# A change to a kernel

A Trainium2 kernel in raw Bass. Each change is traced through the code before it is run; then its result is given, and at the end why.

## The inputs

From the reference program:

~~~python
kernel_name = 'mk_perceiver_d2_seqx_r4_6875f8'
~~~

The reference program's inputs, by name, type and shape:

~~~text
x: float32 [2, 256, 256]
ctx_1024: float32 [2, 4096, 256]
L0_xattn_Wq: float32 [256, 512]
L0_xattn_Wk: float32 [256, 512]
L0_xattn_Wv: float32 [256, 512]
L0_xattn_Wo: float32 [512, 256]
L0_xattn_bo: float32 [256]
L0_attn_wq: float32 [256, 256]
L0_attn_wk: float32 [256, 256]
L0_attn_wv: float32 [256, 256]
L0_attn_wgq: float32 [256, 128]
L0_attn_wgk: float32 [256, 128]
L0_attn_wgv: float32 [256, 128]
L0_attn_r_out_w: float32 [128, 256]
L0_attn_gate_local_w: float32 [16, 16]
L0_attn_gate_remote_w: float32 [16, 16]
L0_attn_w_out: float32 [256, 256]
L0_ffn_gate_w: float32 [256, 8]
L0_ffn_w1: float32 [8, 256, 1024]
L0_ffn_b1: float32 [8, 1024]
L0_ffn_w2: float32 [8, 1024, 256]
L0_ffn_b2: float32 [8, 256]
L1_xattn_wq: float32 [256, 256]
L1_xattn_bq: float32 [256]
L1_xattn_wk: float32 [256, 256]
L1_xattn_bk: float32 [256]
L1_xattn_wv: float32 [256, 256]
L1_xattn_bv: float32 [256]
L1_xattn_wo: float32 [256, 256]
L1_xattn_bo: float32 [256]
L1_attn_w: float32 [256]
L1_attn_u: float32 [256]
L1_attn_mix_k: float32 [256]
L1_attn_mix_v: float32 [256]
L1_attn_mix_r: float32 [256]
L1_attn_Wk: float32 [256, 256]
L1_attn_Wv: float32 [256, 256]
L1_attn_Wr: float32 [256, 256]
L1_attn_Wo: float32 [256, 256]
L1_ffn_Wr: float32 [8, 256]
L1_ffn_W1: float32 [8, 256, 1024]
L1_ffn_W2: float32 [8, 1024, 256]
~~~

## The kernel

This version passes the check below. Parts that the changes do not touch are left out, as marked.

~~~python
import numpy as np
import concourse.bass as bass
from concourse import mybir
from contextlib import ExitStack
F32 = mybir.dt.float32
BF16 = mybir.dt.bfloat16
F32R = mybir.dt.float32r
U32 = mybir.dt.uint32
ALU = mybir.AluOpType
ACT = mybir.ActivationFunctionType
AX = mybir.AxisListType
B, S, D = 2, 256, 256
TOK = B * S
TT = TOK // 128
CTX = 4096
CHUNK = 512
NCH = CTX // CHUNK
KT = CHUNK // 128
# ... lines 19 to 21 left out
BLOCK_ENGINES = 4
UNITS = 4
CHUNKS = UNITS * NCH
# ... lines 25 to 34 stand in the diff
        def sb(name, shape, dt=F32):
            return ctx.enter_context(nc.sbuf_tensor(name, shape, dt))
        def sem(name):
            return ctx.enter_context(nc.semaphore(name))
# ... lines 39 to 54 left out
        def at(name, start, shape, dt=F32):
            return nc.alloc_sbuf_tensor_at(name, [128, *shape], dt, offset=base + 4 * start)
        arena = at("arena", 0, [20480])[:]
        q_hi, q_hh, q_lm = (at(f"q_{part}", 20480 + 4096 * n, [16, S], F32R) for n, part in enumerate(("hi", "hh", "lm")))
        c_hi, c_lo = (at(f"c_{part}", 32768 + 1024 * n, [2, CHUNK], F32R) for n, part in enumerate(("hi", "lo")))
        w_split = at("w_split", 34816, [4, 1024], F32R)
        wk_hi, wk_lo, wv_hi, wv_lo = (w_split[:, n, :].rearrange("p (f n) -> p f n", f=2) for n in range(4))
        c_in = at("c_in", 38912, [KT, D])
        qT = at("qT", 39936, [4, TOK])
        V = at("V", 41984, [KT, 512])
        P = at("P", 44032, [4, 1024])
        xn, xnT = P[:, 0, :].rearrange("p (t d) -> p t d", t=TT), P[:, 1, :].rearrange("p (f t) -> p f t", f=2)
        k0 = at("k0", 0, [LAG, HPU0, CHUNK], F32R)
        v0 = at("v0", 18432, [LAG, KT, 256])
# ... lines 69 to 81 stand in the diff
        qm1 = at("qm1", 22144, [HPU1, S], F32R)
        qs1 = at("qs1", 24192, [2, HPU1, S], F32R)
        den1 = at("den1", 28288, [2, S])
        mx1 = at("mx1", 28800, [2, NCH, 16])
        oT1 = at("oT1", 29056, [4, TOK])
        wout1 = at("wout1", 31104, [4, D])
        qT1 = at("qT1", 39936, [2, TOK])
        nat1 = at("nat1", 40960, [3, 2, 256])
        wo_nat = at("wo_nat", 42496, [2, 256])
# ... lines 91 to 96 stand in the diff
        stage_done = sem("stage_done")
        const_ready = sem("const_ready")
# ... lines 99 to 110 left out
            def n(self, key, count):
                return count + self.base[key]
# ... lines 113 to 116 left out
                ahead[e].append(sems[k])
            return Phase(sems, {k: int(k in looped) for k in sems})
# ... lines 119 to 126 stand in the diff
        cross_sems = phase("x", CROSS)
        a0 = Phase(cross_sems, {k: 0 for k in total0})
        a1 = Phase(cross_sems, total0)
        ln_counts = dict(var=1, std=1, xn=TT, tr=1, xT=2)
        ln_sems = {k: sem(f"ln_{k}") for k in ln_counts}
        LN = [Phase(ln_sems, {k: n * total for k, total in ln_counts.items()}) for n in range(6)]
        ring = (bank[0], bank[2], bank[3])
# ... lines 134 to 141 stand in the diff
            return 2 * (NCH * (u // 2) + i)
        def done0(t, use):
            kind, n = use[0], int(use[1:] or 0)
            if kind == "d":
# ... lines 146 to 171 stand in the diff
            place, done = place_of(a, t, use), done0 if a is a0 else done1
            earlier = uses_of(a, t)[:uses_of(a, t).index(use)]
# ... lines 174 to 180 left out
        program = ctx.enter_context(nc.Block())
        def stage_end(eng, n):
            eng.drain().then_inc(stage_done, 1)
            eng.wait_ge(stage_done, BLOCK_ENGINES * n)
# ... lines 185 to 273 left out
        xn_hi, xn_lo = (c[:].rearrange("p a n -> p (a n)").rearrange("p (t d) -> p t d", t=TT) for c in (c_hi, c_lo))
# ... lines 275 to 278 left out
        hT = [h.rearrange("p (m s) -> p m s", m=FM) for h in (c_in[:, :, :].rearrange("p a t -> p (a t)"), P[:, 1, :])]
        yS = V[:, :, :].rearrange("p a t -> p (a t)").rearrange("p (e d) -> p e d", e=E)
        iota_s = P[:, 2, :]
        before = P[:, 3, 0:128]
        @program.sync
# ... lines 284 to 297 stand in the diff
                        sp.wait_ge(a["kl"], a.n("kl", 2 * g + 2))
                    if g:
                        sp.wait_ge(a["s"], a.n("s", 4 * (g - 1) + h + 1))
                    sp.dma_start(w0[0:64, h, :].bitcast(F32), k0[rows, g % LAG, h, :].bitcast(F32)).then_inc(a[f"st{h}"], 16)
                context(0)
                for n, w in ((1, "Wk"), (0, "Wq"), (2, "Wv")):
# ... lines 304 to 324 stand in the diff
                        sp.dma_start(bias[:, 2 * n + f:2 * n + f + 1],
                                     ins[f"L1_xattn_{w}"][128 * f:128 * f + 128].rearrange("(p a) -> p a", a=1)).then_inc(set1["bias"], 16)
                sp.wait_ge(set1["pad"], 1)
                for k in range(4):
                    for j in range(4):
                        h = 4 * k + j
# ... lines 331 to 346 stand in the diff
                    sp.dma_start(la_wqkv[:, n], ins[f"L0_attn_{w}"].rearrange("(f p) n -> p f n", p=128)).then_inc(la["w"], 16)
                for n, w in enumerate(("wgq", "wgk", "wgv")):
                    sp.dma_start(la_wg[:, n], ins[f"L0_attn_{w}"].rearrange("(f p) n -> p f n", p=128)).then_inc(la["w"], 16)
                sp.dma_start(la_rout, ins["L0_attn_r_out_w"]).then_inc(la["w"], 16)
                sp.dma_start(la_wout, ins["L0_attn_w_out"].rearrange("(f p) n -> p f n", p=128)).then_inc(la["w"], 16)
                for n, w in enumerate(("gate_local_w", "gate_remote_w")):
                    for f in range(2):
                        sp.dma_start(la_gcol[:, f, n:n + 1],
                                     ins[f"L0_attn_{w}"][8 * f:8 * f + 8, :].rearrange("h (d a) -> (h d) a", a=1)).then_inc(la["w"], 16)
            def dense_mixture():
                stage_free(2)
                sp.dma_start(gate_w, ins["L0_ffn_gate_w"].rearrange("(f p) e -> p f e", p=128)).then_inc(gm["w"], 16)
                sp.dma_start(b2sb, ins["L0_ffn_b2"]).then_inc(gm["w"], 16)
                sp.dma_start(b1n, ins["L0_ffn_b1"].rearrange("e (m p) -> (e m) p", p=128)).then_inc(gm["w"], 16)
                w1d = ins["L0_ffn_w1"].rearrange("e (f p) n -> e p f n", p=128)
# ... lines 362 to 447 left out
                            pool.tensor_tensor(sum0[:, h, :], low, high, ALU.add).then_inc(a["acc"], 2)
                        else:
                            pool.wait_ge(a["acc"], a.n("acc", count - 4))
                            pool.tensor_tensor(sum0[:, h, :], sum0[:, h, :], low, ALU.add).then_inc(a["acc"], 1)
                            pool.wait_ge(a["acc"], a.n("acc", count + 1))
                            pool.tensor_tensor(sum0[:, h, :], sum0[:, h, :], high, ALU.add).then_inc(a["acc"], 1)
# ... lines 454 to 523 left out
        def _(act):
# ... lines 525 to 533 left out
            def turned(n):
                ln = LN[n]
                act.wait_ge(ln["tr"], ln.n("tr", 1))
                act.activation(xnT[:, 0, :], bank[0][:], ACT.Copy).then_inc(ln["xT"], 1)
# ... lines 538 to 551 stand in the diff
                act.wait_ge(set0["wv"], 16)
                act.activation(wv_hi, raw0[:, 2, :, :], ACT.Copy).then_inc(set0["w0"], 1)
            def cross0():
                a = a0
                def weights_of(u):
                    return unit_of(u)[1]
                def scaled_queries(j):
                    b, n = divmod(j, 4)
                    act.wait_ge(set0["qp"], j + 1)
                    act.activation(qT[:, n, S * b:S * b + S], query_bank(j), ACT.Copy, scale=64 ** -0.5).then_inc(set0["q"], 1)
                def queries(u, h):
                    b, half = unit_of(u)
                    rows = slice(64 * (h % 2), 64 * (h % 2) + 64)
# ... lines 565 to 567 left out
                    for dst in (slice(0, 64), slice(64, 128)):
                        act.activation(qh0[dst, u % 3, h, :], qT[rows, 2 * half + h // 2, S * b:S * b + S], ACT.Copy).then_inc(a["qh"], 1)
                def weights(g, h):
                    act.wait_ge(a["s"], a.n("s", 4 * g + h + 1))
                    if g:
                        act.wait_ge(a["av"], a.n("av", 2 * (g - 1) + h // 2 + 1))
# ... lines 574 to 594 left out
                def mixed(u):
                    b, half = unit_of(u)
# ... lines 597 to 599 left out
                def sums(u):
# ... lines 601 to 603 left out
                    act.activation(den0[:], bank[0][:].rearrange("p (n q) -> p n q", n=2), ACT.Copy).then_inc(a["dc"], 1)
                for t in range(STEPS):
# ... lines 606 to 624 left out
                    if g >= 0 and g % NCH == NCH - 1:
                        mixed(g // NCH)
# ... lines 627 to 635 stand in the diff
            def weights1():
                for n in range(3):
                    act.wait_ge(set1["wT"], n + 1)
                    pt = score[n // 2][:, 512 * (n % 2):512 * (n % 2) + 512]
                    if n == 2:
                        act.activation(wqT1[:], pt.rearrange("p (f n) -> p f n", f=2), ACT.Copy).then_inc(set1["wTc"], 1)
# ... lines 642 to 649 stand in the diff
                def weights(g, n):
                    index = 8 * g + n
                    act.wait_ge(a["s"], a.n("s", index + 1))
                    if index >= PRING:
                        act.wait_ge(a["av"], a.n("av", index - PRING + 1))
                    act.activation(P1[:, index % PRING, :], score[n % 2][:], ACT.Exp).then_inc(a["p"], 1)
                def keys(g):
                    half = unit_of(g // NCH)[1]
                    act.wait_ge(a["kp"], a.n("kp", g + 1))
                    act.activation(ef1[:, g % LAG, 0, :], bank_of(a, g, "k0")[:], ACT.Identity, bias=bias[:, 2 + half:3 + half]).then_inc(a["kh"], 1)
                def values(u, i, n):
                    count = values1(u, i) + n + 1
                    act.wait_ge(a["vp"], a.n("vp", count))
                    act.activation(v1[:, (NCH * (u // 2) + i) % VRING, 2 * n:2 * n + 2, :, 0:16],
                                   bank_of(a, NCH * u + i, f"v{n}")[:].rearrange("p (k h d) -> p k h d", k=2, h=16), ACT.Copy).then_inc(a["v"], 1)
                def shift_row(u):
                    if u:
                        act.wait_ge(a["md"], a.n("md", 16 * u))
                    act.wait_ge(a["mt"], a.n("mt", u + 1))
                    act.activation(shift[0:16, :], score[1][0:16, 0:128], ACT.Copy).then_inc(a["mr"], 1)
                    act.wait_ge(a["mr"], a.n("mr", u + 1))
                    act.dma_start(qs1[96:97, u % 2, :, :].rearrange("a h q -> a (h q)").bitcast(F32), shift[0:16, :].bitcast(F32)).then_inc(a["md"], 16)
                def mixed(u):
                    b, half = unit_of(u)
                    act.wait_ge(a["av"], a.n("av", 8 * NCH * (u + 1)))
                    act.activation(oT1[:, 2 * half:2 * half + 2, S * b:S * b + S], mix[:].rearrange("p (n q) -> p n q", n=2),
                                   ACT.Copy).then_inc(a["ob"], 1)
                def sums(u):
# ... lines 678 to 680 left out
                    act.activation(den1[:], score[1][:, 0:512].rearrange("p (n q) -> p n q", n=2), ACT.Copy).then_inc(a["dc"], 1)
                for t in range(STEPS):
                    g = t - LAG
                    u, i = divmod(t, NCH)
                    if g < 0:
                        keys(t)
# ... lines 687 to 695 stand in the diff
                    if g and g % NCH == 0:
# ... lines 697 to 704 stand in the diff
                        mixed(g // NCH)
                    if t < CHUNKS and u % 2 == 0:
# ... lines 707 to 712 left out
            def local_attention():
                act.wait_ge(la["gt"], 2)
                act.activation(la_gate, bank[2][:, 0:128].rearrange("p (t h) -> p t h", t=TT), ACT.Sigmoid).then_inc(la["g"], 1)
                for t in range(TT):
# ... lines 717 to 723 left out
                    for n in range(1, la_quads[t], 2):
                        act.wait_ge(la["tr"], quads + n + 1)
                        dst = la_LPT if n == la_quads[t] - 1 else la_PT[:, 512 * n:512 * n + 512]
                        act.activation(dst, bank[2 + n % 2][:], ACT.Copy).then_inc(la["pta"], 1)
# ... lines 728 to 802 left out
        def _(pe):
            mm = nc.tensor.matmul
            def layer_norm(n):
                ln = LN[n]
                pe.wait_ge(ln["xn"], ln.n("xn", TT))
                for f in range(2):
# ... lines 809 to 818 stand in the diff
            def place_free(a, t, use):
                before_it = freed(a, t, use)
                if before_it:
                    pe.wait_ge(a[before_it[0]], a.n(*before_it))
                return bank_of(a, t, use)
            def three(dst, pairs):
                for n, (l, r) in enumerate(pairs):
                    last = mm(dst, l, r, start=(n == 0), stop=(n == len(pairs) - 1))
                return last
            def project(dst, cols_of_k, hi, lo, wk):
                (k_hi, k_lo), cols = wk, cols_of_k
                return three(dst, [(w[:, f, cols], v[:, f, :]) for f in range(2) for w, v in ((k_hi, hi), (k_hi, lo), (k_lo, hi))])
            def project_values(dst, k, hi, lo, cols):
                keys = slice(128 * k, 128 * k + 128)
                return three(dst, [(v[:, f, keys], w[:, f, cols]) for f in range(2) for v, w in ((hi, wv_hi), (hi, wv_lo), (lo, wv_hi))])
            def clear_mix(a, u):
                if u:
                    pe.wait_ge(a["ob"], a.n("ob", u))
                for n in range(4):
                    mm(mix[:, 128 * n:128 * n + 128], zeros[:], zeros[:], start=(n == 0), stop=False, skip_group_check=True)
            def cross0():
# ... lines 840 to 855 left out
                def maxima(g, h):
                    u, i = divmod(g, NCH)
                    if i == 0:
                        pe.wait_ge(a["qh"], a.n("qh", 8 * u + 2 * h + 2))
                    if h % 2 == 0:
                        pe.wait_ge(a["kl"], a.n("kl", 2 * g + h // 2 + 1))
                    early = g + 1 < LAG
                    if early and 4 * g + h >= 2:
                        pe.wait_ge(a["red"], a.n("red", 8 * g + 2 * h - 2))
                    for q in range(2):
                        dst = score[h % 2][:, 512 * q:512 * q + 512] if early else place_free(a, g + 1, f"m{2 * h + q}")[:]
                        mm(dst, qh0[:, u % 3, h, 128 * q:128 * q + 128], k0[:, g % LAG, h, :], start=True, stop=True).then_inc(a["ms"], 1)
                def mixture(g, n):
                    u, i = divmod(g, NCH)
# ... lines 870 to 876 left out
                    for k in range(KT):
                        for j in range(2):
                            h = 2 * n + j
                            last = mm(mix[64 * j:64 * j + 64, S * n:S * n + S], v0[:, g % LAG, k, 64 * h:64 * h + 64],
                                      P[:, h, S * k:S * k + S], start=False, stop=False, skip_group_check=True, tile_position=(0, 64 * j))
# ... lines 882 to 897 stand in the diff
                    if u:
                        pe.wait_ge(a["p"], a.n("p", 4 * NCH * u))
                    nc.tensor.transpose(score[1][0:8, 0:128], mneg[:, 0:8], ident[:]).then_inc(a["mt"], 1)
                def sums(u):
                    pe.wait_ge(a["acc"], a.n("acc", 6 * NCH * (u + 1)))
                    pe.wait_ge(a["accd"], a.n("accd", 2 * NCH * (u + 1)))
                    dst = place_free(a, NCH * (u + 1) + LAG, "d")
                    for h in range(HPU0):
                        n, j = divmod(h, 2)
                        for k in range(2):
                            last = mm(dst[64 * j:64 * j + 64, S * n:S * n + S], ones[:, 0:64], sum0[:, h, S * k:S * k + S],
                                      start=(k == 0), stop=(k == 1), tile_position=(0, 64 * j))
                    last.then_inc(a["d"], 1)
                def queries(j):
                    b, n = divmod(j, 4)
# ... lines 913 to 918 left out
                for t in range(STEPS):
# ... lines 920 to 949 left out
                    if t < CHUNKS:
                        if t == 0:
# ... lines 952 to 960 stand in the diff
            def output(setup, a, oT, wout, sums):
# ... lines 962 to 972 left out
            def weights1():
                pe.wait_ge(set1["w"], 64)
                for n in range(3):
                    w = (1, 2, 0)[n]
                    for f in range(2):
                        for o in range(2):
# ... lines 979 to 986 stand in the diff
                    pe.wait_ge(set1["wTc"], 1)
# ... lines 988 to 998 left out
                def scores(g, n):
                    u, i = divmod(g, NCH)
                    quad, k = divmod(n, 4)
                    if i == 0 and n == 0:
                        pe.wait_ge(a["md"], a.n("md", 16 * (u + 1)))
                        pe.wait_ge(a["ql"], a.n("ql", 8 * (u + 1)))
                        pe.wait_ge(a["qs"], a.n("qs", 8 * (u + 1)))
# ... lines 1006 to 1015 left out
                def maxima(g, h):
                    u, i = divmod(g, NCH)
                    if i == 0:
                        pe.wait_ge(a["qh"], a.n("qh", 8 * u + h + 1))
                    if h == 0:
                        pe.wait_ge(a["kh"], a.n("kh", g + 1))
                    early = g + 1 < LAG
                    if early and 8 * g + h >= 2:
                        pe.wait_ge(a["red"], a.n("red", 16 * g + 2 * h - 2))
                    for q in range(2):
                        dst = score[h % 2][:, 512 * q:512 * q + 512] if early else place_free(a, g + 1, f"m{2 * h + q}")[:]
                        mm(dst, qm1[:, h, 128 * q:128 * q + 128], ef1[:, g % LAG, 0, :], start=True, stop=True).then_inc(a["ms"], 1)
                def mixture(g, quad):
                    u, i = divmod(g, NCH)
                    if i == 0 and quad == 0:
                        clear_mix(a, u)
                    if quad == 0:
                        pe.wait_ge(a["v"], a.n("v", values1(u, i) + 2))
                    for k in range(KT):
                        index = 8 * g + 4 * quad + k
                        pe.wait_ge(a["p"], a.n("p", index + 1))
                        for j in range(4):
                            h = 8 * (u % 2) + 4 * quad + j
                            last = mm(mix[32 * j:32 * j + 17, S * quad:S * quad + S], v1[:, (NCH * (u // 2) + i) % VRING, k, h, :],
                                      P1[:, index % PRING, S * j:S * j + S], start=False, stop=False, skip_group_check=True,
                                      tile_position=(0, 32 * j))
# ... lines 1042 to 1054 stand in the diff
                    if u:
                        pe.wait_ge(a["p"], a.n("p", 8 * NCH * u))
                    nc.tensor.transpose(score[1][0:16, 0:128], mneg[:, 0:16], ident[:]).then_inc(a["mt"], 1)
                def sums(u):
                    pe.wait_ge(a["ob"], a.n("ob", u + 1))
                    pe.wait_ge(a["p"], a.n("p", 8 * NCH * (u + 1)))
                    pe.wait_ge(a["mr"], a.n("mr", min(u + 2, UNITS)))
                    b, half = unit_of(u)
                    for n in range(2):
                        last = mm(score[1][:, S * n:S * n + S], den_pick[:], oT1[:, 2 * half + n, S * b:S * b + S], start=True, stop=True)
                    last.then_inc(a["d"], 1)
                for t in range(STEPS):
                    g = t - LAG
                    u, i = divmod(t, NCH)
# ... lines 1069 to 1075 left out
                    if g < 0:
                        for h in range(8):
                            if t:
                                maxima(t - 1, h)
                            if h == 1:
# ... lines 1081 to 1089 stand in the diff
                    if g == 0:
                        pe.wait_ge(set1["st"], 1)
# ... lines 1092 to 1095 left out
                    for n in range(8):
                        if n == 1 and g and g % NCH == 0:
                            pe.wait_ge(a["dc"], a.n("dc", g // NCH))
# ... lines 1099 to 1106 stand in the diff
                            mixture(g, 0)
                    if t < CHUNKS:
# ... lines 1109 to 1123 left out
            def local_attention():
                pe.wait_ge(la["w"], 192)
                step = [0]
                def project(pairs, out=None):
                    n = step[0]
                    if n >= 2:
                        pe.wait_ge(la["pe"], n - 1)
                    dst = bank[2 + n % 2][:] if out is None else out
                    width = pairs[0][1].free_size()
                    for k, (l, r) in enumerate(pairs):
                        last = mm(bank[2 + n % 2][:, 0:width], l, r, start=(k == 0), stop=(k == len(pairs) - 1))
                    last.then_inc(la["pj"], 1)
                    step[0] += 1
# ... lines 1137 to 1258 left out
            def rwkv():
# ... lines 1260 to 1270 left out
                for n, (w, src) in enumerate(((0, rw_xk), (1, rw_xv), (2, rw_xr))):
                    pe.wait_ge(rw["mx"], n + 1)
                    for m in range(2):
                        dst = (score[0][:, 512 * m:512 * m + 512], score[1][:, 512 * m:512 * m + 512], bank[2 + m][:])[n]
# ... lines 1275 to 1286 left out
            def chunk_mixture():
# ... lines 1288 to 1299 left out
                for t in range(TT):
                    pe.wait_ge(cm["pa"], cm.n("pa", t + 1))
                    for n in range(4):
                        f, half = n // 2, n % 2
# ... lines 1304 to 1336 left out
                for e in range(E):
# ... lines 1338 to 1342 left out
                    last.then_inc(cm["tr"], 1)
# ... lines 1344 to 1346 left out
                for t in range(TT):
                    if t >= 2:
                        pe.wait_ge(cm["res"], cm.n("res", t - 1))
                    for e in range(E):
                        last = mm(bank[t % 2][:, 0:D], PWT[:, e, 128 * t:128 * t + 128], yS[:, e, :], start=(e == 0), stop=(e == E - 1))
# ... lines 1352 to 1359 stand in the diff
            layer_norm(1)
            local_attention()
# ... lines 1362 to 1377 left out
        def _(dve):
# ... lines 1379 to 1384 left out
            def normalise(n):
# ... lines 1386 to 1395 left out
                for t in range(TT):
                    v.tensor_scalar(xn[:, t, :], x[:, t, :], mv[:, t, 0:1], rstd[:, t:t + 1], ALU.subtract, ALU.mult).then_inc(ln["xn"], 1)
            def turned(n):
                ln = LN[n]
                dve.wait_ge(ln["tr"], ln.n("tr", 1))
                v.tensor_copy(xnT[:, 1, :], bank[1][:]).then_inc(ln["xT"], 1)
                dve.wait_ge(ln["xT"], ln.n("xT", 2))
# ... lines 1403 to 1411 stand in the diff
            def low_weights(setup, n, lo, src, hi):
                dve.wait_ge(setup["w0"], n + 1)
                v.tensor_tensor(lo, src, hi.bitcast(F32), ALU.subtract).then_inc(setup["whl"], 1)
            def divide(a, u, oT, den):
                b, half = unit_of(u)
                out = oT[:, 2 * half:2 * half + 2, S * b:S * b + S]
                dve.wait_ge(a["dc"], a.n("dc", u + 1))
                dve.wait_ge(a["ob"], a.n("ob", u + 1))
                v.reciprocal(den, den).then_inc(a["rd"], 1)
                dve.wait_ge(a["rd"], a.n("rd", u + 1))
                return v.tensor_tensor(out, out, den, ALU.mult)
            def cross0():
                a = a0
                def reduce(g, h):
                    u, i = divmod(g, NCH)
                    for q in range(2):
                        n = 2 * h + q
                        dve.wait_ge(a["ms"], a.n("ms", 8 * g + n + 1))
                        v.tensor_reduce(mx0[:, u % 2, i, n:n + 1], bank_of(a, g + 1, f"m{n}")[:], AX.X, ALU.max).then_inc(a["red"], 1)
                def maximum(u):
                    dve.wait_ge(a["red"], a.n("red", 8 * NCH * (u + 1)))
# ... lines 1433 to 1435 left out
                def low_keys(g, n):
# ... lines 1437 to 1439 left out
                    v.tensor_tensor(k0[0:64, g % LAG, 2 * n + 1, :], src[64:128], k0[64:128, g % LAG, 2 * n + 1, :].bitcast(F32),
                                    ALU.subtract).then_inc(a["kl"], 1)
                def low_queries(u, h):
                    b, half = unit_of(u)
                    rows = slice(64 * (h % 2), 64 * (h % 2) + 64)
                    dve.wait_ge(a["qh"], a.n("qh", 8 * u + 2 * h + 2))
                    if u >= 2 and h == 0:
                        dve.wait_ge(a["s"], a.n("s", 4 * NCH * (u - 1)))
                    v.tensor_tensor(ql0[0:64, u % 2, h, :], qT[rows, 2 * half + h // 2, S * b:S * b + S], qh0[rows, u % 3, h, :].bitcast(F32),
                                    ALU.subtract).then_inc(a["ql"], 1)
                def sums(g):
                    u, i = divmod(g, NCH)
                    low, high = P[:, 3, 0:512], P[:, 3, 512:1024]
                    dve.wait_ge(a["p"], a.n("p", 4 * g + 4))
                    if i == 0:
                        if u:
                            dve.wait_ge(a["d"], a.n("d", u))
                        v.tensor_tensor(sum0[:, 3, :], low, high, ALU.add).then_inc(a["accd"], 2)
                    else:
                        dve.wait_ge(a["accd"], a.n("accd", 2 * g))
                        v.tensor_tensor(sum0[:, 3, :], sum0[:, 3, :], low, ALU.add).then_inc(a["accd"], 1)
                        dve.wait_ge(a["accd"], a.n("accd", 2 * g + 1))
# ... lines 1462 to 1468 stand in the diff
                low_weights(set0, 1, wv_lo, raw0[:, 2, :, :], wv_hi)
                for t in range(STEPS):
# ... lines 1471 to 1482 left out
                        low_keys(t, 1)
                    if g > 0 and g % NCH == 0:
# ... lines 1485 to 1491 stand in the diff
                divide(a, UNITS - 1, oT0, den0[:]).then_inc(a["o"], 1)
                residual(set0)
# ... lines 1494 to 1497 left out
            def cross1():
                a = a1
# ... lines 1500 to 1506 left out
                def high_queries(u):
                    b, half = unit_of(u)
                    if u:
                        dve.wait_ge(a["qs"], a.n("qs", 8 * u))
                        dve.wait_ge(a["ql"], a.n("ql", 8 * u))
                    for h in range(HPU1):
                        v.tensor_scalar(qm1[:, h, :], qT1[:, half, S * b:S * b + S], mask_16th[:, h:h + 1], None, ALU.mult).then_inc(a["qh"], 1)
                def low_queries(u, h):
                    b, half = unit_of(u)
# ... lines 1516 to 1521 left out
                def reduce(g, h):
                    u, i = divmod(g, NCH)
                    for q in range(2):
                        n = 2 * h + q
                        dve.wait_ge(a["ms"], a.n("ms", 16 * g + n + 1))
                        v.tensor_reduce(mx1[:, u % 2, i, n:n + 1], bank_of(a, g + 1, f"m{n}")[:], AX.X, ALU.max).then_inc(a["red"], 1)
                def maximum(u):
                    dve.wait_ge(a["red"], a.n("red", 16 * NCH * (u + 1)))
                    if u:
                        dve.wait_ge(a["mt"], a.n("mt", u))
                    v.tensor_reduce(mneg[:, 0:16], mx1[:, u % 2, :, :].rearrange("p c m -> p m c"), AX.X, ALU.max, negate=True).then_inc(a["m"], 1)
                def low_keys(g):
                    half = unit_of(g // NCH)[1]
                    dve.wait_ge(a["kh"], a.n("kh", g + 1))
                    v.scalar_tensor_tensor(out=ef1[:, g % LAG, 1, :], in0=bank_of(a, g, "k0")[:], scalar=bias[:, 2 + half:3 + half],
                                           in1=ef1[:, g % LAG, 0, :].bitcast(F32), op0=ALU.add, op1=ALU.subtract).then_inc(a["kl"], 1)
                def finish(u):
                    b, half = unit_of(u)
                    link(divide(a, u, oT1, den1[:]))
                    for k in (2 * half, 2 * half + 1):
                        last = v.tensor_scalar(oT1[:, k, S * b:S * b + S], oT1[:, k, S * b:S * b + S], bias[:, 4 + k:5 + k], None, ALU.add)
                    last.then_inc(a["o"], 1)
# ... lines 1544 to 1551 stand in the diff
                    u, i = divmod(t, NCH)
                    if t == 1:
# ... lines 1554 to 1561 left out
                    for h in range(HPU1):
# ... lines 1563 to 1566 left out
                            reduce(t - 1, h)
                        if 1 <= t < LAG:
# ... lines 1569 to 1585 stand in the diff
                        low_queries(u, 2 * i - 2)
                        low_queries(u, 2 * i - 1)
                finish(UNITS - 1)
                residual(set1)
            def local_attention():
                link(v.tensor_reduce(la_xs, xnT.rearrange("p f (n g) -> p f n g", g=GRP), AX.X, ALU.add))
                for c in range(2):
                    last = v.tensor_scalar(la_xp[:, :, :, c, :], la_xs.rearrange("p f (b n) -> p f b n", b=B), 1.0 / GRP, None, ALU.mult)
# ... lines 1594 to 1645 left out
                for t in range(TT):
# ... lines 1647 to 1649 left out
                    for n in range(0, la_quads[t], 2):
                        dve.wait_ge(la["tr"], quads + n + 1)
                        dst = la_LPT if n == la_quads[t] - 1 else la_PT[:, 512 * n:512 * n + 512]
# ... lines 1653 to 1882 left out
~~~

## The check

Each version is built for the chip and then run in the instruction-level simulator with its race detector on. The run must end, and the outputs must be finite and agree with the reference within bounds. A version can fail by a data race, a semaphore race, a deadlock, NaN or inf, wrong values, a read of memory that it has not written, or a refusal by the build. The simulator fills memory that was never written with NaN and refuses most reads of bytes that still belong to an earlier tile.

## Change 1, to the kernel above

~~~diff
--- before.py
+++ after.py
@@ -25,10 +25,18 @@
 LAG = NCH + 1
 STEPS = CHUNKS + LAG
 HPU0, HPU1 = 4, 8
+TURNED = CHUNKS // 2
 VRING = 10
 PRING = 6
 def unit_of(u):
     return divmod(u, 2)
+def half_index(g):
+    u, i = divmod(g, NCH)
+    return NCH * (u // 2) + i
+def is_turned(g):
+    return 0 <= g < CHUNKS and g // NCH % 2 == 0
+def turned_up_to(g):
+    return sum(is_turned(n) for n in range(g + 1))
 def perceiver(nc, ins, out):
     ctx = ExitStack()
     with ctx:
@@ -69,13 +77,14 @@
         w0 = at("w0", 27648, [HPU0, CHUNK], F32R)
         sum0 = at("sum0", 29696, [HPU0, 512])
         qh0 = at("qh0", 31744, [3, HPU0, S], F32R)
-        c_hi0, c_lo0 = (at(f"c_{part}0", 41984 + 1024 * n, [2, CHUNK], F32R) for n, part in enumerate(("hi", "lo")))
+        c_hi0, c_lo0 = c0 = [at(f"c_{part}0", 41984 + 1024 * n, [2, CHUNK], F32R) for n, part in enumerate(("hi", "lo"))]
         ql0 = at("ql0", 48128, [2, HPU0, S], F32R)
         den0 = at("den0", 50176, [2, S])
         mx0 = at("mx0", 50688, [2, NCH, 8])
         raw0 = at("raw0", 15360, [3, 2, 512])
         oT0 = qT
         wout0 = at("wout0", 34816, [4, D])
+        c1 = [(at("c_hi1", 38912, [2, CHUNK], F32R), at("c_lo1", 43008, [2, CHUNK], F32R)), (c_hi, c_lo)]
         ef1 = at("ef1", 0, [LAG, 2, CHUNK], F32R)
         v1 = at("v1", 9216, [VRING, KT, 16, 17])
         st1 = at("st1", 20096, [4, CHUNK], F32R)
@@ -91,6 +100,7 @@
         P1 = at("P1", 44032, [PRING, 1024])
         wo_pad = at("wo_pad", 46080, [2, 512])
         wqT1 = at("wqT1", 47104, [2, 256])
+        split_ctx = nc.dram_tensor("split_ctx", (B, NCH, 2, 128, 2 * CHUNK), F32).ap()
         bank = [ctx.enter_context(nc.psum_tensor(f"bank{i}", [128, 512], F32)) for i in (0, 1)]
         score = [ctx.enter_context(nc.psum_tensor(f"score{i}", [128, 1024], F32)) for i in range(2)]
         bank += [ctx.enter_context(nc.psum_tensor(f"bank{i}", [128, 512], F32)) for i in (6, 7)]
@@ -119,8 +129,8 @@
         def signal_ahead(eng, name):
             for s in ahead[name]:
                 eng.sem_inc(s, 1)
-        CROSS = "ctx tr ch cl kp kh kl vp v ms red m mt mr md qh qs ql s p av st0 st1 st2 st3 acc accd d dc rd o ob"
-        total0 = dict(ctx=16 * CHUNKS, tr=2 * CHUNKS, ch=2 * CHUNKS, cl=2 * CHUNKS, kp=2 * CHUNKS, kh=2 * CHUNKS, kl=2 * CHUNKS,
+        CROSS = "ctx tr ch cl cw cr kp kh kl vp v ms red m mt mr md qh qs ql s p av st0 st1 st2 st3 acc accd d dc rd o ob"
+        total0 = dict(ctx=16 * TURNED, tr=2 * TURNED, ch=2 * TURNED, cl=2 * TURNED, cw=32 * TURNED, cr=32 * TURNED, kp=2 * CHUNKS, kh=2 * CHUNKS, kl=2 * CHUNKS,
                       vp=2 * CHUNKS, v=2 * CHUNKS, ms=8 * CHUNKS, red=8 * CHUNKS, m=UNITS, mt=UNITS, mr=UNITS, md=16 * UNITS,
                       qh=8 * UNITS, qs=0, ql=4 * UNITS, s=4 * CHUNKS, p=4 * CHUNKS, av=2 * CHUNKS, acc=6 * CHUNKS, accd=2 * CHUNKS,
                       st0=16 * CHUNKS, st1=16 * CHUNKS, st2=16 * CHUNKS, st3=16 * CHUNKS, d=UNITS, dc=UNITS, rd=UNITS, o=UNITS, ob=UNITS)
@@ -134,8 +144,7 @@
         mix = bank[1]
         order0 = ["d", *(f"m{n}" for n in range(8)), "k0", "k1", "v0", "v1", "t0", "t1"]
         place0 = {use: n % 3 for n, use in enumerate(order0)}
-        order1 = ["t0", "t1", *(f"m{n}" for n in range(16)), "k0", "v0", "v1"]
-        early1 = ["k0", "v0", "v1", "t0", "t1"]
+        order1 = [*(f"m{n}" for n in range(16)), "k0", "v0", "v1"]
         def query_bank(j):
             return score[1][:, 512 * j:512 * j + S] if j < 2 else mix[:, 0:S]
         def values1(u, i):
@@ -146,26 +155,26 @@
                 return ("dc", (t - LAG) // NCH) if t > LAG and (t - LAG) % NCH == 0 else None
             if kind == "m":
                 return ("red", 8 * (t - 1) + n + 1) if LAG <= t <= CHUNKS else None
-            chunk = t + (kind == "t")
-            return ({"t": "cl", "k": "kl", "v": "v"}[kind], 2 * chunk + n + 1) if 0 <= chunk < CHUNKS else None
+            if kind == "t":
+                return ("cl", 2 * half_index(t + 1) + n + 1) if is_turned(t + 1) else None
+            return ({"k": "kl", "v": "v"}[kind], 2 * t + n + 1) if 0 <= t < CHUNKS else None
         def done1(t, use):
             kind, n = use[0], int(use[1:])
             if kind == "m":
-                return ("red", 16 * (t - 1) + n + 1) if t <= CHUNKS else None
-            chunk = t + (kind == "t" and t < LAG)
-            if not 0 <= chunk < CHUNKS or (kind == "t" and t < LAG <= chunk):
+                return ("red", 16 * (t - 1) + n + 1) if LAG <= t <= CHUNKS else None
+            if not 0 <= t < CHUNKS:
                 return None
             if kind == "v":
                 return ("v", values1(t // NCH, t % NCH) + n + 1) if t // NCH % 2 == 0 else None
-            return ("kl", t + 1) if kind == "k" else ("cl", 2 * chunk + n + 1)
+            return ("kl", t + 1)
         def uses_of(a, t):
-            return order0 if a is a0 else order1 if t >= LAG else early1
+            return order0 if a is a0 else order1
         def place_of(a, t, use):
             if a is a0:
                 return place0[use]
             if use[0] == "m":
                 return 1 + int(use[1:]) % 2
-            return 0 if t >= LAG else {"k0": 0, "v0": 1, "v1": 2, "t0": 1, "t1": 2}[use]
+            return 0 if t >= LAG else {"k0": 0, "v0": 1, "v1": 2}[use]
         def bank_of(a, t, use):
             return ring[place_of(a, t, use)]
         def freed(a, t, use):
@@ -284,14 +293,26 @@
         def _(sp):
             signal_ahead(sp, "sp")
             sp.dma_start(x[:], ins["x"].rearrange("b (u p) d -> p (b u) d", p=128)).then_inc(x_in, 16)
+            def stage_free(n):
+                sp.wait_ge(stage_done, BLOCK_ENGINES * n)
             def cross0():
                 a = a0
                 chunks = ins["ctx_1024"].rearrange("b (c k p) d -> (b c) p k d", k=KT, p=128)
                 def context(g):
+                    if g:
+                        sp.wait_ge(a["tr"], a.n("tr", 2 * half_index(g)))
+                    sp.dma_start(c_in[:], chunks[half_index(g)]).then_inc(a["ctx"], 16)
+                def store_split(g):
                     u, i = divmod(g, NCH)
-                    if g:
-                        sp.wait_ge(a["tr"], a.n("tr", 2 * g))
-                    sp.dma_start(c_in[:], chunks[NCH * (u // 2) + i]).then_inc(a["ctx"], 16)
+                    sp.wait_ge(a["cl"], a.n("cl", 2 * half_index(g) + 2))
+                    for part in range(2):
+                        sp.dma_start(split_ctx[u // 2, i, part], c0[part][:].rearrange("p f n -> p (f n)").bitcast(F32)).then_inc(a["cw"], 16)
+                def load_split(g):
+                    u, i = divmod(g, NCH)
+                    sp.wait_ge(a["vp"], a.n("vp", 2 * g))
+                    sp.wait_ge(a["cw"], a.n("cw", 32 * turned_up_to(g)))
+                    for part in range(2):
+                        sp.dma_start(c0[part][:].rearrange("p f n -> p (f n)").bitcast(F32), split_ctx[u // 2, i, part]).then_inc(a["cr"], 16)
                 def stage_keys(g, h):
                     rows = slice(64 * (h % 2), 64 * (h % 2) + 64)
                     if h == 0:
@@ -304,21 +325,37 @@
                     sp.dma_start(raw0[:, n, :, :], ins[f"L0_xattn_{w}"].rearrange("(f p) n -> p f n", p=128)).then_inc(set0[w.lower()], 16)
                 sp.dma_start(row[0:1, 0:D], ins["L0_xattn_bo"].rearrange("(a n) -> a n", a=1)).then_inc(set0["bias"], 16)
                 context(1)
+                store_split(0)
                 for t in range(STEPS):
                     g = t - LAG + 1
                     if 0 <= g < CHUNKS:
                         for h in range(HPU0):
                             stage_keys(g, h)
-                    if t + 2 < CHUNKS:
+                    if is_turned(t + 2):
                         context(t + 2)
+                    if is_turned(t + 1):
+                        store_split(t + 1)
+                    if t + 1 < CHUNKS and not is_turned(t + 1):
+                        load_split(t + 1)
                     if t == CHUNKS:
                         sp.wait_ge(a["vp"], a.n("vp", 2 * CHUNKS))
                         sp.dma_start(wout0[:], ins["L0_xattn_Wo"].rearrange("(k p) n -> p k n", p=128)).then_inc(set0["wo"], 16)
+            def load_split1(g):
+                a, (u, i) = a1, divmod(g, NCH)
+                if g >= 2:
+                    before_u, before_i = divmod(g - 2, NCH)
+                    if before_u % 2 == 0:
+                        sp.wait_ge(a["vp"], a.n("vp", values1(before_u, before_i) + 2))
+                    else:
+                        sp.wait_ge(a["kp"], a.n("kp", g - 1))
+                for part in range(2):
+                    sp.dma_start(c1[g % 2][part][:].rearrange("p f n -> p (f n)").bitcast(F32), split_ctx[u // 2, i, part]).then_inc(a["cr"], 16)
             def weights1():
                 for n, w in enumerate(("wq", "wk", "wv")):
                     sp.dma_start(nat1[:, n, :, :], ins[f"L1_xattn_{w}"].rearrange("(o p) n -> p o n", p=128)).then_inc(set1["w"], 16)
                 sp.dma_start(wo_nat[:], ins["L1_xattn_wo"].rearrange("(o p) n -> p o n", p=128)).then_inc(set1["w"], 16)
-                sp.dma_start(c_in[:], ins["ctx_1024"][0, 0:CHUNK].rearrange("(k p) d -> p k d", p=128)).then_inc(a1["ctx"], 16)
+                sp.wait_ge(a0["cw"], a0.n("cw", 32 * TURNED))
+                load_split1(0)
                 sp.dma_start(row[0:1, 0:D], ins["L1_xattn_bo"].rearrange("(a n) -> a n", a=1)).then_inc(set1["bias"], 16)
                 for n, w in enumerate(("bq", "bk")):
                     for f in range(2):
@@ -331,16 +368,9 @@
                         sp.dma_start(bias[32 * j:32 * j + 16, 4 + k:5 + k],
                                      ins["L1_xattn_bv"][16 * h:16 * h + 16].rearrange("(p a) -> p a", a=1)).then_inc(set1["bias"], 16)
             def cross1():
-                a = a1
-                chunks = ins["ctx_1024"].rearrange("b (c k p) d -> (b c) p k d", k=KT, p=128)
-                def context(g):
-                    u, i = divmod(g, NCH)
-                    sp.wait_ge(a["tr"], a.n("tr", 2 * g))
-                    sp.dma_start(c_in[:], chunks[NCH * (u // 2) + i]).then_inc(a["ctx"], 16)
+                stage_free(3)
                 for g in range(1, CHUNKS):
-                    context(g)
-            def stage_free(n):
-                sp.wait_ge(stage_done, BLOCK_ENGINES * n)
+                    load_split1(g)
             def local_attention():
                 stage_free(1)
                 for n, w in enumerate(("wq", "wk", "wv")):
@@ -538,14 +568,17 @@
             def layer_norm(n):
                 deviation(n)
                 turned(n)
-            def context_high(a, dst, t, g, f):
-                act.wait_ge(a["tr"], a.n("tr", 2 * g + f + 1))
-                act.activation(dst[:, f, :], bank_of(a, t, f"t{f}")[:], ACT.Copy).then_inc(a["ch"], 1)
+            def context_high(g, f):
+                a = a0
+                act.wait_ge(a["tr"], a.n("tr", 2 * half_index(g) + f + 1))
+                if f == 0 and is_turned(g - 1):
+                    act.wait_ge(a["cw"], a.n("cw", 32 * turned_up_to(g - 1)))
+                act.activation(c_hi0[:, f, :], bank_of(a, g - 1, f"t{f}")[:], ACT.Copy).then_inc(a["ch"], 1)
             def weights0():
                 act.activation(bias[:, 0:TT], ones[:, 0:TT], ACT.Sqrt)
                 deviation(0)
                 for f in range(2):
-                    context_high(a0, c_hi0, -1, 0, f)
+                    context_high(0, f)
                 act.wait_ge(set0["wk"], 16)
                 act.activation(wk_hi, raw0[:, 1, :, :], ACT.Copy).then_inc(set0["w0"], 1)
                 turned(0)
@@ -627,9 +660,9 @@
                     if t < CHUNKS:
                         for n in range(2):
                             values(t, n)
-                    if t + 1 < CHUNKS:
+                    if is_turned(t + 1):
                         for f in range(2):
-                            context_high(a, c_hi0, t, t + 1, f)
+                            context_high(t + 1, f)
                     if t % NCH in (2, 3, 4, 5) and t // NCH + 1 < UNITS:
                         queries(t // NCH + 1, t % NCH - 2)
                 sums(UNITS - 1)
@@ -642,8 +675,6 @@
                     else:
                         hi = (wk_hi, wv_hi)[n]
                         act.activation(hi[:, :, 0:256], pt.rearrange("p (f n) -> p f n", f=2), ACT.Copy).then_inc(set1["w0"], 1)
-                for f in range(2):
-                    context_high(a1, c_hi, -1, 0, f)
             def cross1():
                 a = a1
                 act.wait_ge(set1["bias"], 16 * 21)
@@ -687,9 +718,6 @@
                         if u % 2 == 0:
                             values(u, i, 0)
                             values(u, i, 1)
-                        if t + 1 < LAG:
-                            for f in range(2):
-                                context_high(a, c_hi, t, t + 1, f)
                         if t == NCH:
                             shift_row(0)
                         continue
@@ -697,8 +725,6 @@
                         sums(g // NCH - 1)
                     for n in range(8):
                         weights(g, n)
-                        if n in (1, 4) and t < CHUNKS:
-                            context_high(a, c_hi, t, t, n // 4)
                     if t < CHUNKS:
                         keys(t)
                     if g % NCH == NCH - 1:
@@ -809,10 +835,11 @@
                     for t in range(TT):
                         last = nc.tensor.transpose(bank[f][:, 128 * t:128 * t + 128], xn[:, t, 128 * f:128 * f + 128], ident[:])
                 last.then_inc(ln["tr"], 1)
-            def turn(a, t, g, f):
+            def turn(g, f):
+                a = a0
                 if f == 0:
-                    pe.wait_ge(a["ctx"], a.n("ctx", 16 * g + 16))
-                dst = place_free(a, t, f"t{f}")
+                    pe.wait_ge(a["ctx"], a.n("ctx", 16 * half_index(g) + 16))
+                dst = place_free(a, g - 1, f"t{f}")
                 for k in range(KT):
                     last = nc.tensor.transpose(dst[:, 128 * k:128 * k + 128], c_in[:, k, 128 * f:128 * f + 128], ident[:])
                 last.then_inc(a["tr"], 1)
@@ -882,16 +909,18 @@
                     last.then_inc(a["av"], 1)
                 def keys(g, n):
                     half = unit_of(g // NCH)[1]
-                    if n == 0:
-                        pe.wait_ge(a["cl"], a.n("cl", 2 * g + 2))
+                    if n == 0 and is_turned(g):
+                        pe.wait_ge(a["cl"], a.n("cl", 2 * half_index(g) + 2))
+                    elif n == 0:
+                        pe.wait_ge(a["cr"], a.n("cr", 32 * half_index(g) + 32))
                     dst = place_free(a, g, f"k{n}")
                     tile = 128 * (2 * half + n)
-                    project(dst[:], slice(tile, tile + 128), c_hi0, c_lo0, (wk_hi, wk_lo)).then_inc(a["kp"], 1)
+                    project(dst[:], slice(tile, tile + 128), *c0, (wk_hi, wk_lo)).then_inc(a["kp"], 1)
                 def values(g, n):
                     half = unit_of(g // NCH)[1]
                     dst = place_free(a, g, f"v{n}")
                     for k in (2 * n, 2 * n + 1):
-                        last = project_values(dst[:, 256 * (k % 2):256 * (k % 2) + 256], k, c_hi0, c_lo0, slice(256 * half, 256 * half + 256))
+                        last = project_values(dst[:, 256 * (k % 2):256 * (k % 2) + 256], k, *c0, slice(256 * half, 256 * half + 256))
                     last.then_inc(a["vp"], 1)
                 def shift_row(u):
                     pe.wait_ge(a["m"], a.n("m", u + 1))
@@ -952,9 +981,9 @@
                             pe.wait_ge(set0["whl"], 2)
                         values(t, 0)
                         values(t, 1)
-                    if t + 1 < CHUNKS:
-                        turn(a, t, t + 1, 0)
-                        turn(a, t, t + 1, 1)
+                    if is_turned(t + 1):
+                        turn(t + 1, 0)
+                        turn(t + 1, 1)
                 pe.wait_ge(set0["wo"], 16)
                 pe.wait_ge(set0["bias"], 16)
                 output(set0, a, oT0, wout0, sums)
@@ -979,8 +1008,6 @@
                             last = nc.tensor.transpose(score[n // 2][:, 512 * (n % 2) + 256 * f + 128 * o:512 * (n % 2) + 256 * f + 128 * o + 128],
                                                        nat1[:, w, o, 128 * f:128 * f + 128], ident[:])
                     last.then_inc(set1["wT"], 1)
-                for f in range(2):
-                    turn(a1, -1, 0, f)
             def cross1():
                 a = a1
                 def queries():
@@ -1042,13 +1069,13 @@
                         last.then_inc(a["av"], 1)
                 def keys(g):
                     half = unit_of(g // NCH)[1]
-                    pe.wait_ge(a["cl"], a.n("cl", 2 * g + 2))
+                    pe.wait_ge(a["cr"], a.n("cr", 32 * g + 32))
                     dst = place_free(a, g, "k0")
-                    project(dst[:], slice(128 * half, 128 * half + 128), c_hi, c_lo, (wk_hi, wk_lo)).then_inc(a["kp"], 1)
+                    project(dst[:], slice(128 * half, 128 * half + 128), *c1[g % 2], (wk_hi, wk_lo)).then_inc(a["kp"], 1)
                 def values(g, n):
                     dst = place_free(a, g, f"v{n}")
                     for k in (2 * n, 2 * n + 1):
-                        last = project_values(dst[:, 256 * (k % 2):256 * (k % 2) + 256], k, c_hi, c_lo, slice(0, 256))
+                        last = project_values(dst[:, 256 * (k % 2):256 * (k % 2) + 256], k, *c1[g % 2], slice(0, 256))
                     last.then_inc(a["vp"], 1)
                 def shift_row(u):
                     pe.wait_ge(a["m"], a.n("m", u + 1))
@@ -1081,9 +1108,6 @@
                                 keys(t)
                             if h in (3, 5) and u % 2 == 0:
                                 values(t, h // 2 - 1)
-                        if t + 1 < LAG:
-                            turn(a, t, t + 1, 0)
-                            turn(a, t, t + 1, 1)
                         if t == NCH:
                             shift_row(0)
                         continue
@@ -1099,8 +1123,6 @@
                         scores(g, n)
                         if t <= CHUNKS and n < ahead_of:
                             maxima(t - 1, n)
-                        if n in (1, 4) and t < CHUNKS:
-                            turn(a, t, t, n // 4)
                         if n == 1 and t > CHUNKS + 1 and g % NCH:
                             mixture(g - 1, 1)
                         if n == 5:
@@ -1352,8 +1374,8 @@
                     last.then_inc(cm["s"], 1)
             signal_ahead(pe, "pe")
             pe.wait_ge(const_ready, 1)
-            turn(a0, -1, 0, 0)
-            turn(a0, -1, 0, 1)
+            turn(0, 0)
+            turn(0, 1)
             layer_norm(0)
             cross0()
             stage_end(pe, 1)
@@ -1403,9 +1425,10 @@
             def layer_norm(n):
                 normalise(n)
                 turned(n)
-            def context_low(a, hi, lo, t, g, f):
-                dve.wait_ge(a["ch"], a.n("ch", 2 * g + f + 1))
-                v.tensor_tensor(lo[:, f, :], bank_of(a, t, f"t{f}")[:], hi[:, f, :].bitcast(F32), ALU.subtract).then_inc(a["cl"], 1)
+            def context_low(g, f):
+                a, (hi, lo) = a0, c0
+                dve.wait_ge(a["ch"], a.n("ch", 2 * half_index(g) + f + 1))
+                v.tensor_tensor(lo[:, f, :], bank_of(a, g - 1, f"t{f}")[:], hi[:, f, :].bitcast(F32), ALU.subtract).then_inc(a["cl"], 1)
             def reduce_early(a, mx, per_chunk, g, h):
                 dve.wait_ge(a["ms"], a.n("ms", per_chunk * g + 2 * h + 2))
                 v.tensor_reduce(mx[:, 0, g, 2 * h:2 * h + 2], score[h % 2][:].rearrange("p (q k) -> p q k", q=2), AX.X, ALU.max).then_inc(a["red"], 2)
@@ -1462,7 +1485,7 @@
                         v.tensor_tensor(sum0[:, 3, :], sum0[:, 3, :], high, ALU.add).then_inc(a["accd"], 1)
                 def context_of(g):
                     for f in range(2):
-                        context_low(a, c_hi0, c_lo0, g - 1, g, f)
+                        context_low(g, f)
                 context_of(0)
                 turned(0)
                 low_weights(set0, 0, wk_lo, raw0[:, 1, :, :], wk_hi)
@@ -1485,7 +1508,7 @@
                         divide(a, g // NCH - 1, oT0, den0[:]).then_inc(a["o"], 1)
                     if g >= 0:
                         sums(g)
-                    if t + 1 < CHUNKS:
+                    if is_turned(t + 1):
                         context_of(t + 1)
                     if t % NCH in (1, 2, 3, 4) and t < CHUNKS:
                         low_queries(t // NCH, t % NCH - 1)
@@ -1544,8 +1567,6 @@
                 output_weights()
                 for n, (lo, hi) in enumerate(((wk_lo, wk_hi), (wv_lo, wv_hi))):
                     low_weights(set1, n, lo[:, :, 0:256], score[0][:, 512 * n:512 * n + 512].rearrange("p (f n) -> p f n", f=2), hi[:, :, 0:256])
-                for f in range(2):
-                    context_low(a, c_hi, c_lo, -1, 0, f)
                 dve.wait_ge(set1["bias"], 16 * 21)
                 for t in range(STEPS):
                     g = t - LAG
@@ -1569,17 +1590,12 @@
                             reduce_early(a, mx1, 16, t - 1, h)
                         if t < LAG and h == 1:
                             low_keys(t)
-                        if LAG <= t < CHUNKS and h in (2, 5):
-                            context_low(a, c_hi, c_lo, t, t, h // 4)
                     if i == 0 and 0 < t <= CHUNKS:
                         maximum(u - 1)
                     if LAG <= t < CHUNKS and ahead_of == 8:
                         low_keys(t)
                     if g > 0 and g % NCH == 0:
                         finish(g // NCH - 1)
-                    if t + 1 < LAG:
-                        for f in range(2):
-                            context_low(a, c_hi, c_lo, t, t + 1, f)
                     if i == 0 and 0 < t < CHUNKS:
                         high_queries(u)
                     if i in (1, 2, 3, 4) and t < CHUNKS:
~~~

### Trace

1. Hunks in order.
- Helpers: `half_index`, `is_turned`, `turned_up_to`, `TURNED = 16`.
- SBUF: `c0` names the pair at words 41984 and 43008. `c1` has two slots: (38912, 43008) and (`c_hi`, `c_lo`).
- DRAM: `split_ctx`.
- Semaphores: `cw` and `cr`; totals of `ctx`, `tr`, `ch`, `cl` change.
- PSUM: `order1` loses `t0`, `t1`; `early1` goes; `done0`, `done1` and `place_of` follow.
- SP: `store_split`, `load_split`, `load_split1`; `stage_free` moves up.
- ACT, PE, DVE: context turns remain only for cross0 chunks of units 0 and 2. `keys` waits on `cr` for the others and for all of cross1.

2. Counts. `CHUNKS = 32`, `NCH = 8`, `LAG = 9`. Turned chunks are 0..7 and 16..23, giving `half_index` 0..7 and 8..15. Chunks 8 and 24 also have `half_index` 0 and 8. `cl` ends at 32 = 2*16. `cw` ends at 16 pairs of 16+16 = 512 and `cr` the same, as `total0` says. The count of `ctx` is 16 chunks of 16. All bases agree.

3. Do the `cw` increments mix between stores? `store_split(0)` issues two DMAs. `store_split(1)` waits `cl` 4, which needs `ch` 3, and `context_high(1, 0)` has `act.wait_ge(a["cw"], a.n("cw", 32 * turned_up_to(g - 1)))`, namely 32. So pair 1 is issued only after pair 0 has fully landed. At g=16 the ACT wait is skipped since `is_turned(15)` is false, but `load_split(8)` waited `cw` 32*8 = 256, on the same SP queue before `store_split(16)`. The full-count wait closes it.

4. The same wait protects `c_hi0` against overwriting while the store reads. For `c_lo0`, `context_low(1)` waits `ch`, which follows `cw` on ACT. At g=16 the previous contents came from `load_split(15)`; `context_high(16)` waits `tr` 17, issued by PE after `values(15, 1)`, and `keys(15)` had waited `cr`. MATMULs complete in program order, so the readers are done.

5. `cr` in cross0. `load_split(8)` waits `vp` 16 (values of chunk 7 done) and `cw` 256, then two DMAs. `keys(8, 0)` waits 32. `load_split(9)` waits `vp` 18, which needs `keys(8)` and so `cr` 32. Only one pair is ever in flight. At g=24, `vp` 48 and `cr` 32*8+32 = 288: likewise serial, because chunk 15's pair was waited at 256. No mixing here.

6. Could SP deadlock in the cross0 loop? At t=7: `load_split(8)` waits values of chunk 7, computed in PE step 7, where g is negative. At t=15: `stage_keys(7)` first, then `context(17)` waits `tr` 18 from the turn of chunk 16 in PE step 15, then `store_split(16)` waits `cl` 18 from the same step. PE step 15 needs scores of chunk 6, staged at SP t=14. It moves on. At t=31, `is_turned(33)` is false and `t + 1 < CHUNKS` is false, so nothing is issued.

7. `stage_keys(g)` at SP t = g+8 precedes that trip's load, and the load for t+1 is issued before `keys` in PE step t+1 can run. No cycle in the printed lines.

8. PSUM order in cross1. For t < LAG the `m` uses now appear in `order1`, but `done1` returns None for `t < LAG`, and early maxima go to `score`. `place_of` keeps k0, v0, v1 on distinct ring banks for t < 9 and on ring 0 later. How `freed` searches is left out, but the use names it must find exist.

9. SBUF of `c1`. Slot 0 high is 38912..39936, ending where `qT1` starts. Slot 0 low is 43008..44032: `wo_nat` ends at 43008 and `P1` starts at 44032. Slot 1 is 32768..34816, ending at `w_split`. No overlap among these. `V` covers 43008..44032, and whether a stage between the crosses uses it while `load_split1(0)` writes is in left-out lines. The load of chunk 1 into `c_hi`/`c_lo` waits `stage_free(3)`, after the users of `xn_hi`, `xn_lo` if those are in stage 3.

10. `cr` in cross1, with base 512. `load_split1(0)` issues two DMAs with `.then_inc(a["cr"], 16)`; `load_split1(1)` issues two more. Is load 1 ordered after load 0's completion? For g=1, `if g >= 2` skips the wait; only `stage_free(3)` stands between. The stage semaphore counts compute-engine ends; the removed `turn(a1, -1, 0, f)` was the wait on `ctx` in the setup, and no printed line now waits `cr` before `keys(0)`. So up to four DMAs may be outstanding when `keys(0)` waits 512+32.

11. Steady state, independent of that first trip. `load_split1(2)` waits `vp` of chunk 0. That implies only that `keys(0)` saw `cr` 32 above base. Load 1, issued earlier, may still be in flight. Then `keys(1)` waits `pe.wait_ge(a["cr"], a.n("cr", 32 * g + 32))` = base+64. Base+32 came from load 0; the remaining 32 may be 20 from load 1 and 12 from load 2, since each DMA posts up to 16 separate increments as its engines finish. The slots differ (`c1[1]` for chunk 1, `c1[0]` for chunk 2), so `keys(1)` may read a slot that is partly old.

12. Does the SP queue order them? The Trainium skill's DMA page says completion is not FIFO per issuing engine and that two in-flight DMAs sharing one semaphore can let a wait pass early; it asks for one semaphore per in-flight slot. Here two slots share `cr`.

13. A middle trip: `load_split1(11)` waits `kp` base+10, meaning `keys(9)` done and so `cr` at 320 above base. Load 10 is issued after `keys(8)` and may be unfinished; `keys(10)` waits 352, which loads 10 and 11 can fill together. The last: `load_split1(31)` waits `keys(29)`, with load 30 open, and `keys(30)` waits 992 above base. Nearly every trip has it.

14. Contrast: `stage_keys` uses `st{h}` per head, and `set0` has one semaphore per weight. Waits on the total of a group, such as `set1["w"]` at 64, cannot be met by a later member. The wait in `keys(g)` is not a group total, because the next pair is already issued.

15. Weighing. The cross0 part holds through full-count waits. Cross1's double buffer on the single semaphore `cr` lets increments of load g+1 satisfy the wait for load g. The race detector should report the wait at `keys(0)` or `keys(1)` as one that different increments can meet. Values in a simulated run may even be right. A data race on `c1` slots is the same fault's second face; overlap of 43008 with unseen stages is only possible. The forecast is a semaphore race.

Verdict before the run: it fails with a semaphore race (chance of passing: 10 in 100).

### Result

The version failed with a semaphore race.

~~~text
SemaphoreRace: PE (I-9397) waits for semaphore $137 x_cr >= 544, which can be met by SP (I-571) (incremented it to 528), SP (I-572) (incremented it to 544) and also by SP (I-596) (incremented it to 560), SP (I-597) (incremented it to 576): on hardware the wait may pass after either.
~~~

## Trying a fix

Steps 10 to 13 found this fault. The wait of 544 is `keys(0)` of cross1, 512 + 32. I-571 and I-572 are load 0's pair; I-596 and I-597 are load 1's. The two slots of `c1` need separate counts, and `ctx` has no printed use left in cross1.

~~~diff
--- before.py
+++ after.py
@@ -350,5 +350,5 @@
                         sp.wait_ge(a["kp"], a.n("kp", g - 1))
                 for part in range(2):
-                    sp.dma_start(c1[g % 2][part][:].rearrange("p f n -> p (f n)").bitcast(F32), split_ctx[u // 2, i, part]).then_inc(a["cr"], 16)
+                    sp.dma_start(c1[g % 2][part][:].rearrange("p f n -> p (f n)").bitcast(F32), split_ctx[u // 2, i, part]).then_inc(a[("cr", "ctx")[g % 2]], 16)
             def weights1():
                 for n, w in enumerate(("wq", "wk", "wv")):
@@ -1070,5 +1070,6 @@
                 def keys(g):
                     half = unit_of(g // NCH)[1]
-                    pe.wait_ge(a["cr"], a.n("cr", 32 * g + 32))
+                    slot = ("cr", "ctx")[g % 2]
+                    pe.wait_ge(a[slot], a.n(slot, 32 * (g // 2) + 32))
                     dst = place_free(a, g, "k0")
                     project(dst[:], slice(128 * half, 128 * half + 128), *c1[g % 2], (wk_hi, wk_lo)).then_inc(a["kp"], 1)
~~~

Even loads count on `cr` from base 512, odd ones on `ctx` from base 256. Load g + 2 waits for a product of chunk g, whose `keys` waited for the full count of that slot, so each semaphore has one pair in flight. No semaphore or space is added. The remaining risks are a left-out use of `ctx` in cross1, and faults hidden behind the first: readers of words 43008 to 44032, or the search in `freed`. A pass is the likelier end. Chance of passing: 77 in 100.

The patched version passed the check.

The run confirms that the semaphore race is gone and that no fault it hid shows; it was not run on a chip. The patch cures the fault: `cr` and `ctx` each count one slot of `c1`, and the double buffer stays. It gives up only the plain name, as `ctx` now counts odd loads. For chunks 16 to 23, that `keys` comes before the awaited `vp` rests on left-out lines. No other printed place needs mending.

## Why change 1 failed

The deciding rule is on the Trainium skill's DMA page: completion is not FIFO per issuing engine, and when two in-flight loads share a semaphore, a wait that counts only the first can be met by increments of the second. The page asks for one semaphore per in-flight slot. The two DMAs of one pair may share a semaphore, because the wait counts both in full.

Before the change, `context(g)` waited `tr` at `2 * g`, so each load followed the turn of the previous chunk, which had waited for that chunk's full `ctx` count. A chip could be harmed too: by that page `keys(0)` may read `c1[0]` before it has landed (not run).

The trace in hindsight. The forecast was right. Step 10 decided it, with steps 11 to 13 generalising it.

Three statements are false. Step 11 says "Base+32 came from load 0", but that count can itself be met partly by load 1; the conclusion of step 11 survives. Step 10 says that only `stage_free(3)` stands between loads 0 and 1, but `sp.wait_ge(set1["pad"], 1)` in `weights1` stands there too; it does not wait on `cr`, so the conclusion holds. Step 6 says that at t=31 nothing is issued; that is true of `context`, `store_split` and `load_split`, but `stage_keys(23, h)` is still issued.

Steps 8 and 9 left doubts to omitted lines (`freed`, the users of `V` and of `xn_hi`). The patched version keeps that layout and those loads, so the check found no fault there. The data race on `c1` slots in step 15 has the same cause, and the check reports none in the patched version.

To carry over. When a single-buffered DMA load becomes double-buffered, check for each wait whether the next load may already be in flight on the same semaphore, above all on the first trips that skip the guard. An increment that the wait does not count is safe when it is ordered after the wait or after the increments that the wait counted. If it is ordered after neither, give each slot its own semaphore, or issue the next load only after the full count of the earlier one.
